# A change to a kernel

A Trainium2 kernel in raw Bass. Each change is traced through the code before it is run; then its result is given, and at the end why.

## The inputs

From the reference program:

~~~python
kernel_name = 'mk_sandwich_d4_jaxref_r8_c25b3a'
~~~

The reference program's inputs, by name, type and shape:

~~~text
L0_attn_x: float32 [1, 2048, 128]
L0_attn_ln1_w: float32 [128]
L0_attn_ln1_b: float32 [128]
L0_attn_ln2_w: float32 [128]
L0_attn_ln2_b: float32 [128]
L0_attn_time_decay: float32 [128]
L0_attn_time_first: float32 [128]
L0_attn_tmk: float32 [128]
L0_attn_tmv: float32 [128]
L0_attn_tmr: float32 [128]
L0_attn_att_kw: float32 [128, 128]
L0_attn_att_vw: float32 [128, 128]
L0_attn_att_rw: float32 [128, 128]
L0_attn_att_ow: float32 [128, 128]
L0_attn_f_tmk: float32 [128]
L0_attn_f_tmr: float32 [128]
L0_attn_f_kw: float32 [512, 128]
L0_attn_f_rw: float32 [128, 128]
L0_attn_f_vw: float32 [128, 512]
L0_ffn_Win: float32 [128, 64]
L0_ffn_bin_: float32 [64]
L0_ffn_W1: float32 [64, 16]
L0_ffn_b1: float32 [64, 16]
L0_ffn_W2: float32 [64, 16]
L0_ffn_b2: float32 [64]
L0_ffn_Wout: float32 [64, 128]
L0_ffn_bout: float32 [128]
L1_attn_wq: float32 [128, 128]
L1_attn_wk: float32 [128, 128]
L1_attn_wv: float32 [128, 128]
L1_attn_wo: float32 [128, 128]
L1_attn_wg1: float32 [128, 8]
L1_attn_wg2: float32 [8, 128]
L1_attn_norm_w: float32 [128]
L1_ffn_k0: bool [256, 512]
L1_ffn_k1: bool [512, 512]
L1_ffn_k2: bool [512, 128]
L1_ffn_s0: float32 []
L1_ffn_s1: float32 []
L1_ffn_s2: float32 []
L2_attn_in_proj_weight: float32 [3072, 128]
L2_attn_in_proj_bias: float32 [3072]
L2_attn_out_proj_weight: float32 [128, 1024]
L2_attn_out_proj_bias: float32 [128]
L2_ffn_router_w: float32 [64, 128]
L2_ffn_e_bias: float32 [64]
L2_ffn_Wg: float32 [64, 128, 64]
L2_ffn_Wu: float32 [64, 128, 64]
L2_ffn_Wd: float32 [64, 64, 128]
L2_ffn_SWg: float32 [128, 128]
L2_ffn_SWu: float32 [128, 128]
L2_ffn_SWd: float32 [128, 128]
L3_attn_in_proj_w: float32 [512, 128]
L3_attn_conv_w: float32 [256, 1, 4]
L3_attn_conv_b: float32 [256]
L3_attn_x_proj_w: float32 [32, 256]
L3_attn_dt_proj_w: float32 [256, 256]
L3_attn_dt_proj_b: float32 [256]
L3_attn_A_log: float32 [256, 16]
L3_attn_D_param: float32 [256]
L3_attn_out_proj_w: float32 [128, 256]
L3_ffn_gate_w: float32 [16, 128]
L3_ffn_gate_bias: float32 [16]
L3_ffn_w1: float32 [16, 64, 128]
L3_ffn_w2: float32 [16, 128, 64]
L3_ffn_w3: float32 [16, 64, 128]
L3_ffn_ws1: float32 [64, 128]
L3_ffn_ws2: float32 [128, 64]
L3_ffn_ws3: float32 [64, 128]
~~~

## The kernel

This version passes the check below. Parts that the changes do not touch are left out, as marked.

~~~python
from contextlib import ExitStack, contextmanager
import concourse.bass as bass
import numpy as np
from concourse import mybir
P = 128
T = 2048
N = 512
CHUNKS = T // N
TILES = N // P
PAD = 4
LEAD = 3
F32 = mybir.dt.float32
F32R = mybir.dt.float32r
BF16 = mybir.dt.bfloat16
U8 = mybir.dt.uint8
ALU = mybir.AluOpType
ACT = mybir.ActivationFunctionType
AX_X = mybir.AxisListType.X
LAYERS = 8
NORMS = ["pre0", "ln1", "ln2", "post5", "pre6", "post6", "pre7", "post7"]
NORM = {name: i for i, name in enumerate(NORMS)}
ACT_SQUARES = ["ln2", "rms", "post2", "post3", "post4", "post5", "post6", "post7"]
POOL_SQUARES = ["pre0", "ln1", "pre3", "pre4", "pre5", "pre6", "pre7"]
CENTRED = (1, 2, 3, 4, 6)
ROOTS = [("post", 0, 0), ("pre", 1, 0), ("post", 0, 1), ("pre", 1, 1), ("post", 0, 2), ("post", 1, 0),
         ("pre", 1, 2), ("pre", 2, 0), ("post", 0, 3), ("pre", 1, 3), ("post", 1, 1), ("pre", 2, 1),
         ("post", 1, 2), ("pre", 2, 2), ("post", 1, 3), ("pre", 2, 3)]
FRONT_ROOTS = len(ROOTS)
ROOTS += [("rms", 2, 0), ("post", 2, 0), ("rms", 2, 1), ("rms", 2, 2), ("pre", 3, 0), ("post", 2, 1), ("post", 2, 2),
          ("pre", 3, 1), ("rms", 2, 3), ("pre", 3, 2), ("post", 2, 3), ("pre", 3, 3)]
SETTLED = len(ROOTS)
ROOTS += [("post", 3, 0), ("pre", 4, 0), ("post", 3, 1), ("post", 4, 0), ("pre", 4, 1), ("pre", 5, 0), ("post", 3, 2),
          ("post", 4, 1), ("pre", 4, 2), ("pre", 5, 1), ("post", 3, 3), ("post", 4, 2), ("pre", 4, 3), ("pre", 5, 2),
          ("post", 4, 3), ("pre", 5, 3)]
CENTRES = [(2, 0), (2, 1), (2, 2), (2, 3), (3, 0), (3, 1), (4, 0), (3, 2), (4, 1), (3, 3), (4, 2), (4, 3)]
SQUARED = [("rms", 0), ("post2", 0), ("rms", 1), ("rms", 2), ("post2", 1), ("post2", 2), ("rms", 3), ("post2", 3),
           ("post3", 0), ("post3", 1), ("post4", 0), ("post3", 2), ("post4", 1), ("post3", 3), ("post4", 2), ("post4", 3)]
ADDED = [(2, 0), (2, 1), (2, 2), (2, 3), (3, 0), (3, 1), (4, 0), (3, 2), (4, 1), (3, 3), (4, 2), (4, 3)]
HIDDEN = [(3, 0), (3, 1), (3, 2), (3, 3), (4, 0), (4, 1), (5, 0), (4, 2), (5, 1), (4, 3), (5, 2), (5, 3)]
CENTRE_BANKS = (1, 2, 1, 3) + (1, 3) * 4
COMB_BANK = 2
TURNS = [(0, c) for c in range(CHUNKS)] + [(r, c) for half in ((0, 1), (2, 3)) for r in range(1, 5) for c in half]
TURNS += [(5, c) for c in range(CHUNKS)]
SLOTS = (1, 0, 2, 3, 1, 0)
TURNS7 = [(r, c) for half in ((0, 1), (2, 3)) for r in range(9) for c in half]
FIRST7 = 33
TURN7 = 4 * FIRST7
LAST7 = [TURNS7.index((8, c)) for c in range(CHUNKS)]
HALF_LOADED = (None, "row_loaded0", "row_loaded1", "row_loaded2", "row_loaded3")
TURN_BANKS = (2, 3, 6, 7)
ROWS_BEFORE = (512, 512, 64, 64)
ROOTS5 = [("post", 0), ("post", 1), ("post", 2), ("pre", 0), ("post", 3), ("pre", 1), ("pre", 2), ("pre", 3)]
SETUP = {name: i + 1 for order in (("bias_bank", "nam_wc_bank", "nam_bias_bank", "wo_bank", "wg_bank", "mo_bank"),
                                   ("bias_ready", "nam_wc", "nam_bias", "mo_ready"),
                                   ("zeroed", "rest_ready", "decay_negated", "nam_setup", "wo_read", "setup2",
                                    "f_setup")) for i, name in enumerate(order)}
FR_BANKS = (0, 1, 2, 5)
FK_BANKS = (4, 3)
FV_BANK, NAM_S_BANK, CENTRE_BANK = 0, 1, 7
ROOT_BANKS = (5, 6)
NAM_BANKS = (2, 3, 4, 0)
Q_BANKS = (7, 1)
BIG = 1e30
C_BANK = 5
DA_BANKS = (2, 3, 6)
# ... lines 66 to 72 stand in the diff
    [("kw", 128), ("vw", 128), ("rw", 128), ("ow", 128), ("frw", 128), ("fkw", 512), ("fvw", 512),
     ("vec", 12)],
    [("win", 128), ("wout", 128), ("w1", 8), ("b1", 8), ("w2", 8), ("bin", 1), ("b2", 1), ("bout", 1)],
    [("wq", 128), ("wk", 128), ("wv", 1024), ("wg1", 8), ("wg2", 128), ("wo", 128), ("norm_w", 1),
     ("head_sum", 1024), ("head_mean", 128)],
    [("s", 3)],
    [("wv", 1024), ("wo", 1024), ("bv", 8), ("bo", 1)],
    [("router", 64), ("bias", 64), ("before", 64)],
    [("wx", 256), ("conv", 8), ("wz", 256), ("wbc", 192), ("wdt", 512), ("wout", 256),
     ("conv_b", 2), ("dt_b", 2), ("a_log", 32), ("d", 2)],
    [("router", 16), ("bias", 16), ("before", 64)],
]
AT = []
for _cols in LAYOUT:
    _at, _o = {}, 0
    for _name, _w in _cols:
        _at[_name] = (_o, _o + _w)
        _o += _w
    AT.append(_at)
WIDTH = [sum(w for _, w in cols) for cols in LAYOUT]
PAIR = 3 * 128
DERIVED = 1024
ARENA = [4 * 1024, 4 * 1024]
def cols(c, off=0, n=N):
    return bass.ds(c * N + off, n) if not isinstance(c, int) else slice(c * N + off, c * N + off + n)
class Chain:
    def __init__(self, eng, sem):
        self.eng, self.sem, self.n, self.reg = eng, sem, 0, 0
    def __call__(self, ins):
        ins.then_inc(self.sem, 1)
        self.n += 1
    def wait(self, but=0):
        self.eng.wait_ge(self.sem, self.reg + (self.n - but))
    @contextmanager
    def each(self, count, per):
        start, reg = self.n, self.reg
        with self.eng.Fori(0, count) as i:
            self.reg = reg + i * per
            yield i
        assert self.n - start == per, (self.n - start, per)
        self.reg = reg
        self.n = start + count * per
def x_at(layer):
    return CHUNKS * (layer - 2) if layer else 0
def h_at(layer):
    return CHUNKS * (layer - 2) if layer else 0
def x_count(layer, c):
    return CHUNKS + ADDED.index((layer, c)) + 1
def h_count(layer, c):
    if 3 <= layer <= 5:
        return CHUNKS + HIDDEN.index((layer, c)) + 1
    return h_at(layer) + c + 1
def centred_count(layer, c):
# ... lines 126 to 156 left out
def sandwich(nc, x, out, weights, bools, moe0, moe1, consts, selectors, rope):
    ctx = ExitStack()
    with ctx:
        def sb(name, shape, dt=F32):
            return ctx.enter_context(nc.sbuf_tensor(name, shape, dt))
        names = """w_loaded bools_loaded tables_loaded consts_loaded x_loaded pair_loaded0 pair_loaded1
# ... lines 163 to 172 left out
            za_ready dt_bank dt_ready dl_ready du_ready bc_bank bc_step dt_clipped bcp_ready b_copied
            cb_bank da_ready db_ready hs_done hc_ready hc_pool c_loaded0 c_loaded1 sum_done carry_saved x_parts dut_bank x_bank
            x_hi_ready x_split gu_hi_ready gu_split d_hi_ready d_split hh_ready hl_ready sc_copied qr_ready
            a1_split a2_split yg_ready sum_ready back_ready setup_bank setup_read setup_done c_read comb_in
# ... lines 177 to 198 left out
        ps = ctx.enter_context(nc.psum_tensor("ps", [P, 8, N], F32))
        ident, centring, averaging = (const[:, i * 128:(i + 1) * 128] for i in range(3))
        sel_bc = sel
        def W(layer, name, a=0, b=None):
            lo, hi = AT[layer][name]
            return arena[layer % 2][:, lo + a:(hi if b is None else lo + b)]
# ... lines 205 to 208 left out
        def turned(a, n_experts):
            per_bank = N // n_experts
            at = (a % per_bank) * n_experts
            return ps[:, 4 + a // per_bank, at:at + n_experts]
# ... lines 213 to 267 left out
        w7_hi = [parts[:, home, at * PAIR:(at + 1) * PAIR] for home, at in split7]
        w7_lo = [parts[:, home, (at + 1) * PAIR:(at + 2) * PAIR] for home, at in split7]
# ... lines 270 to 296 left out
        def decays(step, i):
            return inflow(step)[:, i, :] if step in BY_PE else flow_bank(step, i)
        def flow(step, i):
            return flow_bank(step, i) if step in BY_PE else inflow(step)[:, i, :]
# ... lines 301 to 304 left out
        def du_turned(c, a, i):
            at = c % 2 * 1024 + a * 2 * P + i * P
            return g[:, 8, at:at + P]
        def b_diag(step):
            use = BY_PE.index(step) % 2
# ... lines 310 to 317 left out
        def c_copy(step):
            k = BY_POOL.index(step) % 2
            return sq[:, k * N:(k + 1) * N]
        def by_pool(step):
            return sum(k <= step for k in BY_POOL)
        def by_dve(step):
            return step + 1 - by_pool(step)
        def by_pe(step):
            return sum(k <= step for k in BY_PE)
# ... lines 327 to 330 left out
        def diag_parts(step):
            return 3 + 5 * (step // 16) + BY_PE.index(step) % 3 + 1
        block = ctx.enter_context(nc.Block())
        @block.sync
        def _(sp):
# ... lines 336 to 341 left out
            for layer in range(LAYERS):
# ... lines 343 to 348 left out
                if layer == 5:
                    sp.wait_ge(s["setup_done"], SETUP["f_setup"])
# ... lines 351 to 364 left out
                if layer == 4:
                    sp.dma_start(sel[:, :, :], selectors[:, 0:32, :]).then_inc(s["tables_loaded"], 16)
                if layer == 2:
                    sp.dma_start(g[:, 10:12, 0:T], rope[:, :, :]).then_inc(s["tables_loaded"], 16)
                if layer == 6:
# ... lines 370 to 372 left out
                    def load_c(k):
                        step = BY_POOL[k]
# ... lines 375 to 380 left out
                    for step in range(STEPS):
# ... lines 382 to 388 left out
                        if step not in BY_PE:
# ... lines 390 to 394 left out
                        if step - 6 in BY_POOL[:-2]:
                            load_c(by_pool(step - 6) + 1)
                if layer == 7:
# ... lines 398 to 402 left out
                    for half in range(2):
# ... lines 404 to 407 left out
                        for r in range(1, 9):
# ... lines 409 to 413 left out
                            if use == 3:
                                sp.wait_ge(s["hs_done"], 2 * STEPS)
                            for j in range(2):
                                row = 64 + 2 * (r - 1) + j
                                sp.dma_start(coef7[use % 4][64 * j:64 * j + 64, :],
                                             coef_dram[row:row + 1, 2 * half * N:2 * (half + 1) * N]
# ... lines 420 to 423 left out
                if layer == 5:
# ... lines 425 to 439 left out
                    def load_half(r, half):
                        for j in range(2):
                            row = 2 * (r - 1) + j
                            sp.dma_start(coef_half(r)[64 * j:64 * j + 64, :],
                                         coef_dram[row:row + 1, 2 * half * N:2 * (half + 1) * N].to_broadcast([64, 2 * N]))\
# ... lines 445 to 483 left out
        def _(pe):
            def mm(o, lhsT, rhs, start=True, stop=True, **kw):
                return nc.tensor.matmul(o, lhsT, rhs, start=start, stop=stop, **kw)
            def centre(base, src, bank, ready="y_ready"):
                for c in range(CHUNKS):
                    pe.wait_ge(s[ready], base + c + 1)
                    mm(ps[:, bank + c, :], centring, src(c)).then_inc(s["centred"], 1)
# ... lines 491 to 521 left out
            mm(ps[:, 7, 1:2], W(0, "rw"), W(0, "vec", 1, 2)).then_inc(s["setup_bank"], 1)
            pe.wait_ge(s["w_loaded"], 32)
            mm(ps[:, 7, 256:257], W(1, "wout")[0:64], W(1, "b2")[0:64]).then_inc(s["setup_bank"], 1)
# ... lines 525 to 534 left out
            pe.wait_ge(s["setup_done"], SETUP["rest_ready"])
            pe.wait_ge(s["mixed_ready"], 1)
            k_of(0)
            for c in range(CHUNKS):
# ... lines 539 to 541 left out
                if c == CHUNKS - 1:
                    pe.wait_ge(s["setup_read"], SETUP["bias_ready"])
                    pe.wait_ge(s["setup_read"], SETUP["nam_wc"])
# ... lines 545 to 551 left out
            def ln2_centre(c):
                pe.wait_ge(s["x1_ready"], c + 1)
                mm(ps[:, 4 + c, :], centring, G(5, c)).then_inc(s["centred"], 1)
# ... lines 555 to 590 left out
            def centre0(c):
# ... lines 592 to 594 left out
                mm(ps[:, CENTRE_BANK, :], centring, y[:, cols(c)]).then_inc(s["centred"], 1)
# ... lines 596 to 601 left out
            def nam_s(c):
                pe.wait_ge(s["h_of1"], c + 1)
                if c == 0:
                    pe.wait_ge(s["setup_read"], SETUP["nam_bias"])
# ... lines 606 to 608 left out
            def nam(c, first, end):
                if c == 0:
                    pe.wait_ge(s["setup_done"], SETUP["nam_setup"])
                if c == 1:
                    pe.wait_ge(s["relu_ready"], 4 * CHUNKS)
                if c == 3 and first == 0:
                    pe.wait_ge(s["fv_used"], CHUNKS)
                    pe.wait_ge(s["setup_done"], SETUP["setup2"])
# ... lines 617 to 637 left out
            def weights_of_2():
                pe.wait_ge(s["fv_used"], CHUNKS)
                mm(ps[:, NAM_BANKS[3], 0:128], W(2, "wo"), centring)
                nc.tensor.transpose(ps[0:8, NAM_BANKS[3], 128:256], W(2, "wg1"), ident).then_inc(s["setup_bank"], 1)
            def weights_of_gate():
                pe.wait_ge(s["setup_done"], SETUP["wo_read"])
                mm(ps[:, NAM_BANKS[3], 256:384], wg1_t[0:8], W(2, "wg2")[0:8]).then_inc(s["setup_bank"], 1)
# ... lines 645 to 654 left out
            mm(ps[:, NAM_S_BANK, 0:1], centring, nam_bias_of).then_inc(s["setup_bank"], 1)
# ... lines 656 to 790 left out
            def comb_centred():
                pe.wait_ge(s["comb_ready"], 1)
                mm(ps[:, COMB_BANK, 256:384], comb_t, centring)
                mm(ps[:, COMB_BANK, 384:385], centring, comb_sum).then_inc(s["comb_bank"], 1)
# ... lines 795 to 895 left out
            def experts(layer, n_experts, pairs, order, r0):
                pe.wait_ge(s["x_ready"], x_at(layer) + CHUNKS)
                pe.wait_ge(s["x_split"], CHUNKS * (order + 2))
                def product(o, slot, at, hi, lo, start=True, stop=True):
                    hi_w, lo_w = w_hi[slot][:, at:at + 128], w_lo[slot][:, at:at + 128]
# ... lines 901 to 924 left out
                def coef_turn(half):
# ... lines 926 to 928 left out
                    for c in (2 * half, 2 * half + 1):
                        for a in range(TILES):
                            at = (c * TILES + a) * n_experts
                            last = nc.tensor.transpose(ps[0:n_experts, TURN_BANKS[c], a * P:(a + 1) * P],
                                                       y[:, at:at + n_experts], ident)
# ... lines 934 to 959 left out
                    for k in (0, 1):
                        round_of(2 * i + (2 * begun + r0 + 2 + k), 1 - k, (k,))
                round_of(r0 + pairs, 1, (0,), True)
                down_product(4 * (r0 + pairs) + 1, 1, 1, False, True)
                centre5(0)
                down_product(4 * (r0 + pairs) + 2, 2, 1, False, True)
                centre5(1)
                down_product(4 * (r0 + pairs) + 3, 3, 1, False, True)
                var5("post", 0)
                centre5(2)
                var5("post", 1)
                centre5(3)
            def centre5(c):
                pe.wait_ge(s["y_ready"], y_before(5) + c + 1)
                mm(ps[:, c, :], centring, y[:, cols(c)]).then_inc(s["centred"], 1)
            def var5(kind, c):
                if kind == "post":
                    pe.wait_ge(s["sq_act"], CHUNKS * ACT_SQUARES.index("post5") + c + 1)
                else:
                    pe.wait_ge(s["sq_pool"], CHUNKS * POOL_SQUARES.index("pre6") + c + 1)
                    pe.wait_ge(s["rstd_ready"], root5_count("post", c))
                mm(ps[:, 4 + c, :], averaging, sq[:, cols(c)]).then_inc(s["var_ready"], 1)
            def xs(c):
                h(6, c)
                for i in range(2):
                    mm(ps[:, 4 * i + c, :], W(6, "wx", i * 128, i * 128 + 128), H(c)).then_inc(s["in_bank"], 1)
            experts(5, 64, 32, 0, 0)
            pe.wait_ge(s["w_loaded"], 7 * 16)
            var5("post", 2)
            var5("pre", 0)
            var5("post", 3)
            var5("pre", 1)
            xs(0)
            var5("pre", 2)
            xs(1)
            var5("pre", 3)
            xs(2)
            xs(3)
            for c in range(CHUNKS):
                pe.wait_ge(s["xs_ready"], 2 * c + 2)
                for i in range(2):
                    mm(ps[:, 4 * i + c, :], W(6, "wz", i * 128, i * 128 + 128), H(c)).then_inc(s["in_bank"], 1)
            for c in range(CHUNKS):
                pe.wait_ge(s["za_ready"], 4 * c + 4)
                for k in range(2):
                    last = mm(ps[0:96, c, :], W(6, "wbc", k * 96, k * 96 + 96), G(k, c), k == 0, k == 1)
                last.then_inc(s["bc_bank"], 1)
                for i in (1, 0):
                    if i == 0:
                        pe.wait_ge(s["b_copied"], c + 1)
                    for k in range(2):
                        last = mm(ps[:, 4 * i + c, :],
# ... lines 1012 to 1024 stand in the diff
                        at = 256 + (c * TILES + a) * 16
                        last = mm(ps[:, 0, at:at + 16], bc_whole[:, c * N + a * P:c * N + (a + 1) * P], ident[0:96, 0:16])
                last.then_inc(s["dut_bank"], 1)
            def du_into(bank, c, half):
                for a in (2 * half, 2 * half + 1):
                    for i in range(2):
                        at = (a % 2 * 2 + i) * P
# ... lines 1032 to 1037 stand in the diff
                    pe.wait_ge(s["x_ready"], x_at(7) + c - 1)
                if half:
                    pe.wait_ge(s["x_parts"], turned_parts(c, 1))
                du_into(4, c, half)
            def inflow_by_pe(step):
                c = step // 16
                pe.wait_ge(s["x_parts"], diag_parts(step))
                for i in range(2):
                    pe.wait_ge(s["hs_done"], 2 * step + i - 2)
                    for a in range(TILES):
                        last = mm(flow(step, i)[:, a * P:(a + 1) * P], du_turned(c, a, i),
                                  b_diag(step)[:, a * P:(a + 1) * P])
                    last.then_inc(s["x_bank"], 1)
            def spread_c(step):
                if step % 16 == 0:
                    pe.wait_ge(s["bcp_ready"], step // 16 + 1)
                if step:
                    pe.wait_ge(s["hc_ready"], by_dve(step) - 1)
                mm(ps[:, C_BANK, :], row(step % 16 + 16), bc_rows[:, cols(step // 16)]).then_inc(s["cb_bank"], 1)
            def sum_n(step):
                if step % 16 == 0:
                    at_least(pe, s["yg_ready"], step // 16)
                if step % 16 in D_STEPS:
                    i = D_STEPS.index(step % 16)
                    mm(ps[:, i, :], diag_d[:, i, :], G(i, step // 16), False, False, skip_group_check=True)
                if step in BY_POOL:
                    pe.wait_ge(s["hc_pool"], by_pool(step))
                else:
                    pe.wait_ge(s["hc_ready"], by_dve(step))
                for i in range(2):
                    last = mm(ps[:, i, :], ident, with_c(step)[:, i, :], step % 16 == 0, step % 16 == 15,
# ... lines 1069 to 1078 stand in the diff
                if c:
                    pe.wait_ge(s["x_ready"], x_at(7) + c)
                if c < 3:
                    pe.wait_ge(s["x_parts"], turned_parts(min(c + 1, 3), 2))
                for k in range(2):
                    last = mm(centred7(c), wout_centred[:, k * 128:k * 128 + 128], G(2 + k, c), k == 0, k == 1)
                last.then_inc(s["centred"], 1)
            def post6_var(c):
                pe.wait_ge(s["sq_act"], post6_count(ACT_SQUARES.index("post6"), c))
                if 0 < c < 3:
                    pe.wait_ge(s["sc_clipped"], 2 + c)
                mm(variance7(c), averaging, squares7).then_inc(s["var_ready"], 1)
            def pre7_var(c):
                pe.wait_ge(s["sq_act"], pre7_count(ACT_SQUARES.index("post6"), c))
                mm(variance7(c), averaging, squares7).then_inc(s["var_ready"], 1)
            def router7(c):
                h(7, c)
                for a in range(TILES):
                    last = mm(variance7(c)[:, 16 * a:16 * a + 16], normed[:, c * N + a * P:c * N + (a + 1) * P],
                              W(7, "router"))
                last.then_inc(s["sc_bank"], 1)
            def coef_turned7(c):
                bank = ps[:, c, :]
                pe.wait_ge(s["coef_ready"], 3 + c // 2)
                if c < 2:
                    pe.wait_ge(s["yg_ready"], CHUNKS)
                else:
                    pe.wait_ge(s["sc_clipped"], 6)
                for a in range(TILES):
                    at = (c % 2 * TILES + a) * 16
                    last = nc.tensor.transpose(bank[0:16, a * P:(a + 1) * P], coef_out7(c // 2)[:, at:at + 16], ident)
                last.then_inc(s["ct_bank"], 1)
            pe.wait_ge(s["w_loaded"], 16 * LAYERS)
            for step in range(STEPS):
                c, n = step // 16 - 1, step % 16
                if step + 1 in BY_PE:
                    inflow_by_pe(step + 1)
                if step - 3 in BY_POOL:
                    sum_n(step - 3)
                if step >= 2 and step - 2 not in BY_POOL:
# ... lines 1119 to 1128 stand in the diff
                    if n == 13 and c < 2:
# ... lines 1130 to 1137 stand in the diff
                mm(o, hi_w, lo, False, False, skip_group_check=True)
                return mm(o, lo_w, hi, False, stop, skip_group_check=True)
            def gate_up7(n):
                r, c = TURNS7[n]
                gb, ub = (4, 5) if n % 2 == 0 else (7, 6)
                pe.wait_ge(s["gu_split"], FIRST7 + r + 1)
                pe.wait_ge(s["x_split"], CHUNKS * 2 + c + 1)
                if n == 0:
                    pe.wait_ge(s["x_ready"], x_at(7) + 3)
                    pe.wait_ge(s["hc_ready"], by_dve(STEPS - 1))
                elif n == 1:
                    pe.wait_ge(s["sc_clipped"], 5)
                    pe.wait_ge(s["hs_done"], 2 * STEPS)
                else:
                    pe.wait_ge(s["sg_ready"], TURN7 + n - 1)
                product7(ps[:, gb, :], r, 0, x7_hi[:, cols(c)], x7_lo[:, cols(c)]).then_inc(s["g_bank"], 1)
                if n >= 2:
                    pe.wait_ge(s["hid_ready"], TURN7 + n - 1)
                product7(ps[:, ub, :], r, 128, x7_hi[:, cols(c)], x7_lo[:, cols(c)]).then_inc(s["u_bank"], 1)
            def down7(n):
                r, c = TURNS7[n]
                pe.wait_ge(s["hl_ready"], TURN7 + n + 1)
                if r == 0:
                    pe.wait_ge(s["ct_ready"], CHUNKS + 2 * (c // 2 + 1))
                product7(ps[:, c, :], r, 256, hid_hi[:, cols(n % 4)], hid_lo[:, cols(n % 4)], r == 0, r == 8)\
                    .then_inc(s["e_done"], 1)
            def centre7(c):
                pe.wait_ge(s["y_ready"], y_before(7) + c + 1)
                mm(ps[:, c, :], centring, y[:, cols(c)]).then_inc(s["centred"], 1)
            def post7_var(c):
                pe.wait_ge(s["sq_act"], CHUNKS * (ACT_SQUARES.index("post6") + 2) + c + 1)
                if c == 0:
                    pe.wait_ge(s["sg_ready"], TURN7 + len(TURNS7))
                    pe.wait_ge(s["hid_ready"], TURN7 + len(TURNS7))
                mm(ps[:, 4 + c, :], averaging, sq[:, cols(c)]).then_inc(s["var_ready"], 1)
            sum_n(STEPS - 2)
            sum_n(STEPS - 1)
            gate_up7(0)
            out_of(3)
            router7(2)
            post6_var(3)
            gate_up7(1)
            pre7_var(3)
            coef_turned7(0)
            coef_turned7(1)
            router7(3)
            for n in range(2, len(TURNS7)):
                gate_up7(n)
                if n >= 3:
                    down7(n - 3)
                if n == 14:
                    coef_turned7(2)
# ... lines 1190 to 1209 left out
        def _(act):
            chain = Chain(act, s["act_chain"])
            def f(o, i, func, **kw):
                return nc.scalar.activation(o, i, func, **kw)
# ... lines 1214 to 1233 left out
            act.wait_ge(s["setup_done"], SETUP["zeroed"])
            for c in range(CHUNKS):
                act.wait_ge(s["raw_ready"], c + 1)
                f(y[:, cols(c)], ps[:, c, :], ACT.Copy).then_inc(s["y_ready"], 1)
            act.wait_ge(s["w_loaded"], 16)
            f(small[:, 15:16], W(0, "vec", 10, 11), ACT.Exp).then_inc(s["decay_ready"], 1)
            act.wait_ge(s["setup_done"], SETUP["rest_ready"])
            for w, k in (("kw", 4), ("vw", 5), ("rw", 6)):
                f(now_w[w], W(0, w), ACT.Copy, scale=W(0, "vec", k, k + 1))
                last = f(last_w[w], W(0, w), ACT.Copy, scale=rest_of[w])
# ... lines 1244 to 1246 left out
            act.wait_ge(s["setup_bank"], SETUP["bias_bank"])
            f(v_bias, ps[:, 7, 0:1], ACT.Copy)
            f(r_bias, ps[:, 7, 1:2], ACT.Copy).then_inc(s["setup_read"], 1)
            act.wait_ge(s["setup_bank"], SETUP["nam_wc_bank"])
            f(nam_bias_of, ps[:, 7, 256:257], ACT.Identity, bias=W(1, "bout")).then_inc(s["setup_read"], 1)
            act.wait_ge(s["setup_done"], SETUP["decay_negated"])
# ... lines 1253 to 1316 left out
            def copy_k(c):
                act.wait_ge(s["k_bank2"], c + 1)
                f(G(0, c), ps[:, NAM_BANKS[c], :], ACT.Copy).then_inc(s["k2_ready"], 1)
# ... lines 1320 to 1344 left out
            act.wait_ge(s["setup_bank"], SETUP["nam_bias_bank"])
            f(nam_bout, ps[:, NAM_S_BANK, 0:1], ACT.Copy).then_inc(s["setup_read"], 1)
# ... lines 1347 to 1425 left out
            def input_hi(layer, c):
                act.wait_ge(s["h_ready"], h_count(layer, c))
                f(x_hi[:, cols(c)], H(c), ACT.Copy).then_inc(s["x_hi_ready"], 1)
# ... lines 1429 to 1442 left out
            def signs1():
                act.wait_ge(s["setup_done"], SETUP["f_setup"])
# ... lines 1445 to 1450 left out
            def signs0():
                f(sign0, tmp[:, 0:512], ACT.Copy, scale=sign_of[:, 0:1]).then_inc(s["signed"], 1)
# ... lines 1453 to 1457 left out
            def comb_turned():
                act.wait_ge(s["comb_bank"], 1)
                f(comb_t, ps[:, COMB_BANK, 0:128], ACT.Copy)
                f(comb_sum, ps[:, COMB_BANK, 128:129], ACT.Identity, bias=W(4, "bo")).then_inc(s["comb_ready"], 1)
            def comb_copied():
                act.wait_ge(s["comb_bank"], 2)
                f(comb, ps[:, COMB_BANK, 256:384], ACT.Copy)
                f(comb_bias, ps[:, COMB_BANK, 384:385], ACT.Copy).then_inc(s["comb_ready"], 1)
            def gate_up_hi(r, slot, loaded):
                act.wait_ge(s[f"pair_loaded{slot}"], loaded)
                at_least(act, s["u_bank"], 4 * r - 4)
                f(w_hi[slot][:, 0:256], pair_w[slot][:, 0:256], ACT.Copy).then_inc(s["gu_hi_ready"], 1)
            def down_hi(r, slot):
                at_least(act, s["e_done"], 4 * r - 4)
                f(w_hi[slot][:, 256:384], pair_w[slot][:, 256:384], ACT.Copy).then_inc(s["d_hi_ready"], 1)
            def gate_up_hi_early(r, used):
# ... lines 1474 to 1478 left out
                f(w_hi[SLOTS[r]][:, 0:256], pair_w[k][:, 0:256], ACT.Copy).then_inc(s["gu_hi_ready"], 1)
            def down_hi_early(r, used):
                at_least(act, s["e_done"], used)
                f(w_hi[SLOTS[r]][:, 256:384], pair_w[1 - r % 2][:, 256:384], ACT.Copy).then_inc(s["d_hi_ready"], 1)
# ... lines 1483 to 1489 left out
            for k in range(3, 8 * CHUNKS, 4):
# ... lines 1491 to 1493 left out
                f(v_copy(k), ps[:, v_bank(k), :], ACT.Copy).then_inc(s["v_copied"], 1)
# ... lines 1495 to 1591 left out
            def experts(layer, n_experts, pairs, order, r0):
# ... lines 1593 to 1598 left out
                def hidden_hi(n, c):
                    act.wait_ge(s["hid_ready"], n + 1)
                    at_least(act, s["e_done"], n - 3)
                    f(hid_hi[:, cols(c)], g[:, 6, (c % 2) * N:(c % 2 + 1) * N], ACT.Copy).then_inc(s["hh_ready"], 1)
# ... lines 1603 to 1611 left out
                def coef_copied(c, bank):
                    act.wait_ge(s["ct_bank"], CHUNKS * order + c + 1)
                    f(coef_rows[0:n_experts, cols(c)], ps[0:n_experts, bank, :], ACT.Copy).then_inc(s["ct_ready"], 1)
# ... lines 1615 to 1654 left out
            def y_copy5(c):
                act.wait_ge(s["e_done"], CHUNKS * 32 + c + 1)
                f(y[:, cols(c)], ps[:, c, :], ACT.Copy).then_inc(s["y_ready"], 1)
# ... lines 1658 to 1672 left out
            y_copy5(3)
            square5(2)
            root5("post", 1)
            square5(3)
            root5("post", 2)
            root5("pre", 0)
            root5("post", 3)
            root5("pre", 1)
            act.wait_ge(s["w_loaded"], 7 * 16)
            act.wait_ge(s["a_ready"], 1)
            f(neg_a, W(6, "a_log"), ACT.Exp).then_inc(s["a_ready"], 1)
            def xs_copied(c):
                for i in range(2):
                    act.wait_ge(s["in_bank"], 2 * c + i + 1)
                    f(g[:, 8 + i, cols(c, LEAD)], ps[:, 4 * i + c, :], ACT.Copy).then_inc(s["xs_ready"], 1)
            xs_copied(0)
            root5("pre", 2)
            xs_copied(1)
            root5("pre", 3)
            xs_copied(2)
            xs_copied(3)
            def bc_copied(c):
                act.wait_ge(s["bc_bank"], c + 1)
                f(bc_whole[:, cols(c)], ps[0:96, c, :], ACT.Copy).then_inc(s["b_copied"], 1)
            for c in range(CHUNKS):
                for i in range(2):
                    act.wait_ge(s["in_bank"], 2 * CHUNKS + 2 * c + i + 1)
                    f(G(2 + i, c), ps[:, 4 * i + c, :], ACT.Silu).then_inc(s["za_ready"], 1)
                if c >= 2:
                    bc_copied(c - 2)
                for i in range(2):
                    act.wait_ge(s["conv_ready"], 2 * c + i + 1)
                    f(G(i, c), G(4 + i, c), ACT.Silu, bias=W(6, "conv_b", i, i + 1)).then_inc(s["za_ready"], 1)
            use_log_exp()
            for c in range(CHUNKS):
                if c < 2:
                    bc_copied(2 + c)
                for i in (1, 0):
                    act.wait_ge(s["dt_clipped"], 2 * c + 2 - i)
                    chain(f(G(8 + i, c), G(8 + i, c), ACT.Exp))
                    chain.wait()
                    f(G(8 + i, c), G(8 + i, c), ACT.Ln, bias=one).then_inc(s["dt_ready"], 1)
            act.wait_ge(s["dl_ready"], 2 * CHUNKS)
            act.wait_ge(s["a_ready"], 3)
            def state_step(step):
                c, n = step // 16, step % 16
                for i in range(2):
                    if step in BY_PE:
                        act.wait_ge(s["hs_done"], 2 * step - 6)
                    elif 2 * step + i >= 3:
                        act.wait_ge(s["hs_done"], 2 * step + i - 2)
                    f(decays(step, i), G(4 + i, c), ACT.Exp,
                      scale=neg_a[:, n + 16 * i:n + 16 * i + 1]).then_inc(s["da_ready"], 1)
# ... lines 1726 to 1732 stand in the diff
                    act.wait_ge(s["x_bank"], 2 * (by_pe(step) - 2))
                for a in range(TILES):
                    at = (step // 16 * TILES + a) * 16 + step % 16
                    last = f(b_diag(step)[:, a * P:(a + 1) * P], ident, ACT.Copy, scale=b_by_token[:, at:at + 1])
                last.then_inc(s["x_parts"], 1)
            def save_carry(step):
                n = step % 16
                act.wait_ge(s["hs_done"], 2 * step + 2)
                f(carried[:, :, n:n + 1], states(step % 4)[:, :, N - 1:N], ACT.Copy).then_inc(s["carry_saved"], 1)
            def post6_square(c):
                act.wait_ge(s["centred"], CHUNKS * 7 + c + 1)
                f(squares7, centred7(c), ACT.Square).then_inc(s["sq_act"], 1)
            def post6_root(c):
                act.wait_ge(s["var_ready"], post6_count(NORM["post6"], c))
                if c:
                    act.wait_ge(s["rstd_ready"], pre7_count(NORM["post6"], c - 1))
                chain(f(roots7, variance7(c), ACT.Ln, bias=eps5))
                chain.wait()
                f(roots7, roots7, ACT.Exp, scale=-0.5).then_inc(s["rstd_ready"], 1)
            def pre7_square(c):
                act.wait_ge(s["x_ready"], x_at(7) + c + 1)
                f(squares7, resid[:, cols(c)], ACT.Square).then_inc(s["sq_act"], 1)
            def pre7_root(c):
                act.wait_ge(s["var_ready"], pre7_count(NORM["post6"], c))
                chain(f(roots7, variance7(c), ACT.Ln, bias=eps5))
                chain.wait()
                f(variance7(c), roots7, ACT.Exp, scale=-0.5).then_inc(s["rstd_ready"], 1)
            def input7_hi(c):
                act.wait_ge(s["h_ready"], h_count(7, c))
                act.wait_ge(s["sum_done"], 16 * c + 16)
                f(x7_hi[:, cols(c)], H(c), ACT.Copy).then_inc(s["x_hi_ready"], 1)
            def sigmoid7(half):
                both = score7[:, half * 128:(half + 1) * 128]
                act.wait_ge(s["sc_clipped"], 2 * half + 4)
                chain(f(both, both, ACT.Exp, scale=-1.0))
                chain.wait()
                chain(f(both, both, ACT.Ln, bias=one))
                chain.wait()
                f(both, both, ACT.Exp, scale=-1.0).then_inc(s["sc_copied"], 1)
            def coef_copied7(c):
                act.wait_ge(s["ct_bank"], CHUNKS + c + 1)
                f(coef_rows7[:, cols(c)], ps[0:16, c, :], ACT.Copy).then_inc(s["ct_ready"], 1)
            def weights7_hi(r):
                if r < 4:
                    act.wait_ge(s["pair_loaded0"], 272)
                elif r < 8:
                    act.wait_ge(s["pair_loaded1"], 288)
                else:
                    act.wait_ge(s["pair_loaded0"], 288)
                    act.wait_ge(s["gu_split"], FIRST7 + 4)
                if r == 0:
                    act.wait_ge(s["db_ready"], of_rows(47))
                f(w7_hi[r], staged[r], ACT.Copy).then_inc(s["gu_hi_ready"], 1)
            def silu(n):
                act.wait_ge(s["g_bank"], TURN7 + n + 1)
                if n >= 2:
                    act.wait_ge(s["hid_ready"], TURN7 + n - 1)
                else:
                    act.wait_ge(s["db_ready"], len(B_ROWS))
                f(silu7(n), ps[:, 4 if n % 2 == 0 else 7, :], ACT.Silu).then_inc(s["sg_ready"], 1)
            def hidden_hi(n):
                act.wait_ge(s["hid_ready"], TURN7 + n + 1)
                if n >= 4:
                    act.wait_ge(s["e_done"], TURN7 + n - 3)
                else:
                    act.wait_ge(s["hs_done"], 2 * STEPS)
                f(hid_hi[:, cols(n % 4)], hidden7(n), ACT.Copy).then_inc(s["hh_ready"], 1)
            def y_copy(c):
                act.wait_ge(s["e_done"], TURN7 + LAST7[c] + 1)
                f(y[:, cols(c)], ps[:, c, :], ACT.Copy).then_inc(s["y_ready"], 1)
            def post7_square(c):
                act.wait_ge(s["centred"], CHUNKS * 8 + c + 1)
                f(sq[:, cols(c)], ps[:, c, :], ACT.Square).then_inc(s["sq_act"], 1)
            def post7_root(c):
                act.wait_ge(s["var_ready"], NORM["post7"] * CHUNKS + c + 1)
                chain(f(rstd[:, cols(c)], ps[:, 4 + c, :], ACT.Ln, bias=eps5))
                chain.wait()
                f(rstd[:, cols(c)], rstd[:, cols(c)], ACT.Exp, scale=-0.5).then_inc(s["rstd_ready"], 1)
            for step in range(STEPS):
                c, n = step // 16 - 1, step % 16
                state_step(step)
                if step == 1:
                    act.wait_ge(s["dut_bank"], 1)
                    f(b_by_token, ps[:, 0, 256:512], ACT.Copy).then_inc(s["x_parts"], 1)
                    du_copied(0, 0)
                    du_copied(0, 1)
                    act.wait_ge(s["setup_bank"], SETUP["mo_bank"])
                    f(wout_centred, ps[:, 0, 0:256], ACT.Copy).then_inc(s["setup_read"], 1)
                if step >= 2:
                    save_carry(step - 2)
                if step + 3 in BY_PE:
                    diag_of_b(step + 3)
                if n == 13 and c < 2:
                    du_copied(c + 2, 0)
                if n == 1 and 0 <= c < 3:
                    du_copied(c + 1, 1)
                if c >= 0:
                    if n == 6:
                        post6_square(c)
                    if n == 8:
                        post6_root(c)
                    if n == 10:
                        pre7_square(c)
                    if n == 12:
                        pre7_root(c)
                    if n == 14 and c < 2:
                        input7_hi(c)
                if step == 50:
                    sigmoid7(0)
                if step == 60:
                    weights7_hi(0)
                if step == 62:
                    weights7_hi(1)
            weights7_hi(2)
            input7_hi(2)
            post6_square(3)
            post6_root(3)
            pre7_square(3)
            pre7_root(3)
            coef_copied7(0)
            coef_copied7(1)
            sigmoid7(1)
            for n in range(len(TURNS7)):
                silu(n)
                if n:
                    hidden_hi(n - 1)
                if n % 2 == 1 and n < 12:
                    weights7_hi(n // 2 + 3)
                if n == 4:
                    input7_hi(3)
                if n == 15:
                    coef_copied7(2)
                    coef_copied7(3)
                if n == 22:
                    y_copy(0)
                    y_copy(1)
                if n == 26:
                    post7_square(0)
                    post7_square(1)
            hidden_hi(35)
            use_log_exp()
            y_copy(2)
            post7_root(0)
# ... lines 1876 to 1881 left out
            for c in range(CHUNKS):
                act.wait_ge(s["raw_ready"], CHUNKS + c + 1)
                f(tmp[:, cols(c)], ps[:, 4 + c, :], ACT.Copy).then_inc(s["back_ready"], 1)
        @block.gpsimd
        def _(pool):
# ... lines 1887 to 1912 left out
            def rotate_q(c):
                pool.wait_ge(s["tables_loaded"], 16)
# ... lines 1915 to 2001 left out
            for layer in range(2, LAYERS):
# ... lines 2003 to 2051 left out
                if layer == 6:
# ... lines 2053 to 2078 left out
                    def b_times_du(step):
                        if step % 16 == 0:
                            pool.wait_ge(s["du_ready"], step // 16 + 1)
                        if step == 2:
                            pool.wait_ge(s["dl_ready"], 2 * CHUNKS)
# ... lines 2084 to 2101 left out
                    for step in range(STEPS):
                        if step in BY_POOL:
# ... lines 2104 to 2122 left out
        def _(dve):
# ... lines 2124 to 2172 left out
            def running_max(c):
# ... lines 2174 to 2176 left out
                else:
                    dve.wait_ge(s["setup_done"], SETUP["decay_negated"])
                v.tensor_tensor_scan(G(8, c, 1), w_decay.to_broadcast([P, N]), ps[:, c, :],
                                     g[:, 8, cols(c, 0, 1)], ALU.add, ALU.max).then_inc(s["pp_ready"], 1)
            def average(c):
                dve.wait_ge(s["eb_ready"], c + 1)
                dve.wait_ge(s["v_bank"], c + 1)
                dve.wait_ge(s["setup_read"], SETUP["bias_ready"])
# ... lines 2185 to 2221 left out
            chain(v.tensor_reduce(nam_row_mean, W(1, "wout"), AX_X, ALU.add))
# ... lines 2223 to 2225 left out
            chain(v.tensor_scalar(nam_wout_centred, W(1, "wout"), nam_row_mean, None, ALU.subtract))
# ... lines 2227 to 2283 left out
            def rotate_k(c):
                dve.wait_ge(s["tables_loaded"], 16)
# ... lines 2286 to 2329 left out
            dve.wait_ge(s["setup_bank"], SETUP["wo_bank"])
# ... lines 2331 to 2337 left out
            dve.wait_ge(s["setup_bank"], SETUP["wg_bank"])
# ... lines 2339 to 2408 left out
            def lo_of(home, bank, k, done):
                at = slice(k * N, (k + 1) * N)
                v.scalar_tensor_tensor(home[1][:, at], bank, 0.0, home[0][:, at].bitcast(F32),
# ... lines 2412 to 2589 left out
            def glu_early(n):
                r, c = TURNS[n]
                half, at = c // 2, c % 2 * N
                loaded = (HALF_LOADED[r], 32 * (half + 1)) if c % 2 == 0 else None
                glu(n, n % 2, coef_half(r)[:, at:at + N], loaded)
# ... lines 2595 to 2711 left out
            def deltas(c):
                for i in (1, 0):
                    dve.wait_ge(s["dt_ready"], 2 * c + 2 - i)
                    v.scalar_tensor_tensor(G(4 + i, c), ps[:, 4 * i + c, :], W(6, "dt_b", i, i + 1), G(8 + i, c),
                                           ALU.add, ALU.max).then_inc(s["dl_ready"], 1)
            def delta_times_x(c):
                dve.wait_ge(s["dl_ready"], 2 * c + 2)
                tt(g[:, 6:8, cols(c)], g[:, 4:6, cols(c)], g[:, 0:2, cols(c)]).then_inc(s["du_ready"], 1)
# ... lines 2720 to 2729 left out
            def scan(step):
                n = step % 16
                if step not in BY_PE:
                    dve.wait_ge(s["db_ready"], of_rows(step))
                if step >= 4:
                    dve.wait_ge(s["carry_saved"], step - 3)
                    if step - 4 in BY_POOL:
                        dve.wait_ge(s["hc_pool"], by_pool(step - 4))
                for i in range(2):
                    dve.wait_ge(s["da_ready"], 2 * step + i + 1)
                    if step in BY_PE:
# ... lines 2741 to 2779 left out
            for k in range(STEPS):
# ... lines 2781 to 2792 left out
                if k + 1 < STEPS:
                    scan(k + 1)
                if k not in BY_POOL:
# ... lines 2796 to 2822 left out
def kernel(**inputs):
# ... lines 2824 to 2853 left out
    packed = [
# ... lines 2855 to 2859 left out
        dict(win=_np.concatenate([L(1, "Win")] * 2, 1), wout=twice(L(1, "Wout")), w1=halves(L(1, "W1")),
# ... lines 2861 to 2871 left out
        dict(wx=L(6, "in_proj_w")[:256].T, conv=tiled(L(6, "conv_w")[:, 0, :]),
             wz=L(6, "in_proj_w")[256:].T,
             wbc=tiled(_np.concatenate([L(6, "x_proj_w").T] * 3, 1)),
             wdt=tiled(L(6, "dt_proj_w").T), wout=L(6, "out_proj_w"), conv_b=col(L(6, "conv_b")),
# ... lines 2876 to 2886 left out
        E, Hn, I = gate.shape
# ... lines 2888 to 2924 left out
~~~

## The check

Each version is built for the chip and then run in the instruction-level simulator with its race detector on. The run must end, and the outputs must be finite and agree with the reference within bounds. A version can fail by a data race, a semaphore race, a deadlock, NaN or inf, wrong values, a read of memory that it has not written, or a refusal by the build. The simulator fills memory that was never written with NaN and refuses most reads of bytes that still belong to an earlier tile.

## Change 1, to the kernel above

~~~diff
--- before.py
+++ after.py
@@ -66,7 +66,7 @@
 STEPS = 16 * CHUNKS
 D_STEPS = (7, 11)
 BY_POOL = [s for s in range(STEPS - 1) if s % 2 == 1]
-BY_PE = [s for s in range(STEPS) if s % 16 in (6, 10, 14)]
+BY_PE = [s for s in range(STEPS) if s % 16 in (8, 10, 14)]
 B_ROWS = [s for s in range(STEPS) if s not in BY_PE]
 B_LOADED = 16 * len(B_ROWS) // 4
 LAYOUT = [
@@ -1012,13 +1012,6 @@
                                   W(6, "wdt", k * 256 + i * 128, k * 256 + i * 128 + 128), G(k, c),
                                   k == 0, k == 1)
                     last.then_inc(s["dt_bank"], 1)
-            pe.wait_ge(s["dl_ready"], 2 * CHUNKS)
-            for k in range(2):
-                last = mm(ps[:, 0, k * 128:k * 128 + 128], W(6, "wout", k * 128, k * 128 + 128), centring)
-            last.then_inc(s["setup_bank"], 1)
-            pe.wait_ge(s["tables_loaded"], 32)
-            def row(n):
-                return sel_bc[:, n, :]
             def b_turned():
                 for c in range(CHUNKS):
                     for a in range(TILES):
@@ -1032,6 +1025,18 @@
                         last = nc.tensor.transpose(ps[:, bank, at:at + P], g[:, 6 + i, c * N + a * P:c * N + (a + 1) * P],
                                                    ident)
                 last.then_inc(s["dut_bank"], 1)
+            pe.wait_ge(s["dl_ready"], 2)
+            b_turned()
+            pe.wait_ge(s["du_ready"], 1)
+            du_into(4, 0, 0)
+            du_into(1, 0, 1)
+            pe.wait_ge(s["dl_ready"], 2 * CHUNKS)
+            for k in range(2):
+                last = mm(ps[:, 0, k * 128:k * 128 + 128], W(6, "wout", k * 128, k * 128 + 128), centring)
+            last.then_inc(s["setup_bank"], 1)
+            pe.wait_ge(s["tables_loaded"], 32)
+            def row(n):
+                return sel_bc[:, n, :]
             def du_turn(c, half):
                 pe.wait_ge(s["du_ready"], c + 1)
                 if c >= 2:
@@ -1069,10 +1074,6 @@
                               skip_group_check=True)
                 last.then_inc(s["sum_done"], 1)
             spread_c(0)
-            b_turned()
-            pe.wait_ge(s["du_ready"], 1)
-            du_into(4, 0, 0)
-            du_into(7, 0, 1)
             pe.wait_ge(s["setup_read"], SETUP["mo_ready"])
             def out_of(c):
                 pe.wait_ge(s["yg_ready"], c + 1)
@@ -1119,10 +1120,12 @@
                     sum_n(step - 2)
                 if step == STEPS - 2:
                     sum_n(step - 1)
+                if step + 1 < STEPS and step + 1 not in BY_POOL:
+                    spread_c(step + 1)
                 if c >= 0 and step < STEPS:
                     if n == 3:
                         out_of(c)
-                    if n == 6:
+                    if n == 7:
                         post6_var(c)
                     if n == 10:
                         pre7_var(c)
@@ -1130,8 +1133,6 @@
                         router7(c)
                 if c < 2 and n in (11, 15):
                     du_turn(c + 2, n // 15)
-                if step + 1 < STEPS and step + 1 not in BY_POOL:
-                    spread_c(step + 1)
             def product7(o, r, at, hi, lo, start=True, stop=True):
                 hi_w, lo_w = w7_hi[r][:, at:at + 128], w7_lo[r][:, at:at + 128]
                 mm(o, hi_w, hi, start, False, skip_group_check=True)
@@ -1726,7 +1727,7 @@
             def du_copied(c, half):
                 act.wait_ge(s["dut_bank"], 2 * c + half + 2)
                 at = c % 2 * 1024 + half * N
-                f(g[:, 8, at:at + N], ps[:, 7 if (c, half) == (0, 1) else 4, :], ACT.Copy).then_inc(s["x_parts"], 1)
+                f(g[:, 8, at:at + N], ps[:, 1 if (c, half) == (0, 1) else 4, :], ACT.Copy).then_inc(s["x_parts"], 1)
             def diag_of_b(step):
                 act.wait_ge(s["x_parts"], 1)
                 if by_pe(step) > 2:
~~~

### Trace

1. Hunks in order.
- BY_PE goes from n = 6, 10, 14 to n = 8, 10, 14. This touches B_ROWS, diag_parts, x_bank, x_parts, b_diag and the flow banks.
- The wout product (bank 0, columns 0:256, setup_bank), the tables_loaded wait and `row` move below `du_into`.
- b_turned (bank 0, columns 256:512) and du_into for chunk 0 (banks 4 and 1) move above them, behind `dl_ready` 2 and `du_ready` 1.
- The old b_turned block after spread_c(0) is removed; it used bank 7.
- spread_c(step + 1) moves before out_of, the variances and du_turn, and post6_var moves from n == 6 to n == 7.
- du_copied(0, 1) reads bank 1 instead of 7.

2. BY_PE size: three per chunk, 12 in all. B_ROWS keeps 52 entries and B_LOADED stays 16*52//4 = 208.

3. Does diag_parts still match the order of x_parts on ACT? Step 1 gives 3 (b_by_token and two du copies). Diagonals are built at step + 3: steps 5, 7, 11 give 4, 5, 6. du_copied(1, 0) at 13 gives 7 and du_copied(1, 1) at 17 gives 8. The diagonal of 24, at step 21, gives 9, and diag_parts(24) = 3 + 5 + 0 + 1 = 9. For 62, at step 59, the formula gives 3 + 15 + 3 = 21, and ACT has counted 3 + 12 + 6 = 21. The du copies still fall outside the diagonals, so their relative counts are unmoved.

4. Are two diagonal buffers enough with 8 and 10 only two apart? Diagonal 14 (index 2) waits x_bank 2, which is step 8's product. Diagonal 24 waits 2*(4-2) = 4, covering steps 8 and 10. Diagonal 26 waits 6, covering 14. `act.wait_ge(s["x_bank"], 2 * (by_pe(step) - 2))` closes reuse.

5. Can inflow_by_pe(8) block? PE runs it in step 7, needing x_parts 4 (ACT step 5) and hs_done 14, then 15. The latter is the first half of scan(7), fed by ACT's state_step(7). ACT blocks for post6_var only at n == 8 in post6_root. PE reaches that variance first in step 23, after `spread_c(24)`, which needs hc_ready for step 22. No printed cycle appears. Step 9 (hs_done 19) and step 13 (hs_done 27) behave alike: ACT's n == 12 root needs pre7_var, issued by PE at n == 10.

6. Does the earlier spread_c deadlock? For odd step it waits by_dve(step + 1) - 1, the DVE result of step - 1. At step 19 that is step 18, before any result of out_of(0) can come back. At step 15 spread_c(16) needs bcp_ready 2 and step 14; du_turn(1, 1) follows and is wanted by ACT only at step 17. The source of bcp_ready is left out, but its wait was already in this step.

7. b_turned operands: bc_whole for all four chunks. The dt loop waited `b_copied` c + 1, up to 4, so all are written. Bank 0 last held dt of chunk 0, i = 0; deltas(0) reads it as the second dl_ready increment, so `dl_ready` 2 frees it. Bank 4 is freed by the first. du rows of chunk 0 are covered by `du_ready` 1.

8. Bank 1 holds dt of chunk 1, i = 0 (`4 * i + c`). deltas(1) reads it and raises dl_ready to 4. PE waits only dl_ready 2 and du_ready 1. du_ready 1 comes from delta_times_x(0), whose own wait is dl_ready 2. If DVE issues deltas(1) before delta_times_x(0), the strict FIFO of that queue puts the read first; if not, this is an overwrite. The DVE code that places these calls is left out. This place stays open.

9. Bank 1 afterwards: sum_n(0) writes it at step 2. PE waited `setup_read` mo_ready first, which ACT raises after du_copied(0, 1). Closed, for banks 0 and 4 as well.

10. Bank 0 sharing: wout (0:256) now follows dut_bank 1. ACT reads 256:512 after dut_bank 1 and only later waits mo_bank, so no semaphore keeps that read off the wout writes. Columns are disjoint, and the first_mm flag clears bits, not data, as the Trainium skill's PSUM page states, so values survive. The same page makes simultaneous access to one bank an error. Both sides wait dl_ready 8; PE then runs two 128-column products, while ACT first runs four 512-column Exps and waits for hs_done 1. The accesses are far apart in time. A similar unordered pair is printed in bank 7 (column 256 written, column 0 read after bias_bank), which only lowers the concern about a strict bank-level reading.

11. Does removing the old block drop a wait? `du_ready` 1 moved along; mo_ready remains; tables_loaded 32 still precedes spread_c(0).

12. Weighing: counts, buffers and progress close. Two risks remain: bank 1 against deltas(1), first in time and dependent on unseen DVE order, and the unordered bank 0 pair, far apart in time. The riskiest new access is `du_into(1, 0, 1)`, closed only by `pe.wait_ge(s["du_ready"], 1)` if DVE runs one chunk ahead. The forecast is a pass, with a data race as the main alternative.

Verdict before the run: it passes the check (chance of passing: 62 in 100).

### Result

The version failed with a data race.

~~~text
PsumBankConflict: PSUM bank conflict (core 0): Activation READ(ps) and the earlier PE WRITE(ps) both use PSUM bank 0, partitions 0-31, and nothing orders them: the earlier instruction is PE instruction #1811 and engine Activation is only synchronized with PE instructions through #1801.
Prior Instruction I-2056 :  PE Matmult out=[dt.float32@ps_set+128:[[4096, 128], [1, 128]]] in=[dt.float32@const_set+128:[[384, 128], [1, 128]], dt.float32@arena0_set+1352:[[4096, 128], [1, 128]]] start_tensor_calc=True stop_tensor_calc=True tile_size=(128, 128) tile_position=(0, 0)  update:S[setup_bank]++1
Current Instruction I-4316 : ACT Activation wait:S[dut_bank]>=1 out=[dt.float32@arena1_set+128:[[4096, 128], [1, 256]]] in=[dt.float32@ps_set+256:[[4096, 128], [1, 256]], 0, 1, 0] func=ActivationFunctionType.Copy  update:S[x_parts]++1
~~~

## Trying a fix

Step 10 found it: PE #1811 is the second `wout` product, unordered with ACT's `b_by_token` read after `dut_bank` 1. ACT knows PE only through #1801. The read must follow both products; issuing them before `b_turned` supplies that and keeps the early turn.

~~~diff
--- before.py
+++ after.py
@@ -1027,4 +1027,7 @@
                 last.then_inc(s["dut_bank"], 1)
             pe.wait_ge(s["dl_ready"], 2)
+            for k in range(2):
+                last = mm(ps[:, 0, k * 128:k * 128 + 128], W(6, "wout", k * 128, k * 128 + 128), centring)
+            last.then_inc(s["setup_bank"], 1)
             b_turned()
             pe.wait_ge(s["du_ready"], 1)
@@ -1032,7 +1035,4 @@
             du_into(1, 0, 1)
             pe.wait_ge(s["dl_ready"], 2 * CHUNKS)
-            for k in range(2):
-                last = mm(ps[:, 0, k * 128:k * 128 + 128], W(6, "wout", k * 128, k * 128 + 128), centring)
-            last.then_inc(s["setup_bank"], 1)
             pe.wait_ge(s["tables_loaded"], 32)
             def row(n):
~~~

`dut_bank` 1 now follows both products, so ACT's read is ordered after every bank 0 write; the next one waits for `mo_ready`. `dl_ready` 2 frees bank 0 for the products too, and no count changes. The failed run had passed the bank 1 writes without a complaint, which favours step 8. The later moves of `spread_c` and `post6_var`, with left-out flow banks, remain untested and could hide a second fault. Chance of passing: 77 in 100.

The patched version passed the check.

The pass confirms that `dut_bank` 1 now covers both `wout` products; the patched version was not run on a chip. The patch cures the fault and adds no wait. It gives up a little of the change: `b_turned()` now follows the two products in PE order, still ahead of the full `dl_ready` wait. The order for bank 1 still rests on left-out DVE lines, and the moved `spread_c` and `post6_var` were tested only together with the rest.

## Why change 1 failed

The rule comes from the check's message and the Trainium skill's PSUM page: two engines must be kept apart per bank and quadrant, so disjoint columns do not help. Before the change the `wout` products preceded `b_turned()` on PE. Matmuls complete in program order there, so the increment at the end of `b_turned()` also covered them.

On a chip, simultaneous access would raise `PSUM_COLLISION` and could corrupt the read. Whether the accesses overlap is not run: both sides wait for `dl_ready` 8, and ACT then has `Exp` work and an `hs_done` wait before its copy, so overlap looks unlikely but nothing forbids it.

The trace in hindsight. Step 10 reached the exact pair, stating "no semaphore keeps that read off the wout writes", then discounted it because "The accesses are far apart in time". The check asks for an order, and distance in time supplies none.

It also leaned on the bank 7 setup pair as "A similar unordered pair". That was never shown: ACT waits first for count 4 of `raw_ready` and for `rest_ready`, and the increments of both are in omitted lines. The pair could not weaken the rule, and step 12 should have ranked the bank 0 pair as certain.

The open place of step 8, `du_into(1, 0, 1)` against `deltas(1)`, is unchanged in the patched version, and no fault was reported there. The omitted DVE order likely closes it. The counts of steps 3, 4 and 6 hold on a recount.

To carry over. When PE work is moved after an increment it used to precede, list every access of another engine, read or write, that relied on that increment to cover it, and compare the PSUM accesses by bank and quadrant. Disjoint columns or a long expected gap give no order.
